# A change to a kernel

A Trainium2 kernel in raw Bass. Each change is traced through the code before it is run; then its result is given, and at the end why.

## The inputs

From the reference program:

~~~python
kernel_name = 'mk_xattn_ffn_d2_seqx_r4_82f186'
~~~

The reference program's inputs, by name, type and shape:

~~~text
x: float32 [4, 1024, 256]
ctx_1024: float32 [4, 77, 256]
mask_BxS2_ik0: int32 [4, 77]
L0_xattn_W_Q: float32 [256, 256]
L0_xattn_b_Q: float32 [256]
L0_xattn_W_K: float32 [256, 256]
L0_xattn_b_K: float32 [256]
L0_xattn_W_V: float32 [256, 256]
L0_xattn_b_V: float32 [256]
L0_xattn_W_O: float32 [256, 256]
L0_xattn_b_O: float32 [256]
L0_ffn_q_node_w: float32 [15, 256]
L0_ffn_q_node_b: float32 [15]
L0_ffn_q_w1: float32 [16, 256, 64]
L0_ffn_q_b1: float32 [16, 64]
L0_ffn_q_w2: float32 [16, 64, 256]
L0_ffn_q_b2: float32 [16, 256]
L0_ffn_k_node_w: float32 [15, 256]
L0_ffn_k_node_b: float32 [15]
L0_ffn_k_w1: float32 [16, 256, 64]
L0_ffn_k_b1: float32 [16, 64]
L0_ffn_k_w2: float32 [16, 64, 256]
L0_ffn_k_b2: float32 [16, 256]
L0_ffn_v_node_w: float32 [15, 256]
L0_ffn_v_node_b: float32 [15]
L0_ffn_v_w1: float32 [16, 256, 64]
L0_ffn_v_b1: float32 [16, 64]
L0_ffn_v_w2: float32 [16, 64, 256]
L0_ffn_v_b2: float32 [16, 256]
L1_xattn_q_w: float32 [256, 256]
L1_xattn_q_b: float32 [256]
L1_xattn_k_w: float32 [256, 256]
L1_xattn_k_b: float32 [256]
L1_xattn_v_w: float32 [256, 256]
L1_xattn_v_b: float32 [256]
L1_ffn_router_w: float32 [256, 8]
L1_ffn_router_b: float32 [8]
L1_ffn_w_c_fc: float32 [8, 256, 1024]
L1_ffn_b_c_fc: float32 [8, 1, 1024]
L1_ffn_w_gate: float32 [8, 256, 1024]
L1_ffn_b_gate: float32 [8, 1, 1024]
L1_ffn_w_c_proj: float32 [8, 1024, 256]
L1_ffn_b_c_proj: float32 [8, 1, 256]
~~~

## The kernel

This version passes the check below. Parts that the changes do not touch are left out, as marked.

~~~python
import concourse.bass as bass
from concourse import mybir
from contextlib import ExitStack
F32 = mybir.dt.float32
BF16 = mybir.dt.bfloat16
I32 = mybir.dt.int32
U32 = mybir.dt.uint32
ALU = mybir.AluOpType
ACT = mybir.ActivationFunctionType
AX = mybir.AxisListType
P = 128
B, SEQ, D = 4, 1024, 256
NT = B * SEQ // P
TPB = SEQ // P
GT = 4
DC = D // P
# ... lines 17 to 59 left out
def xattn_ffn_kernel(nc, x_in, ctx_in, mask_in, xa, ffn, moe, out):
    es = ExitStack()
    with es:
# ... lines 63 to 69 left out
        ident = sb("ident", [P, P])
# ... lines 71 to 81 left out
        wq = {L: sb(f"wq_{L}", [P, DC, D]) for L in "ac"}
        bq = {L: sb(f"bq_{L}", [P, DC]) for L in "ac"}
        bk = {L: sb(f"bk_{L}", [P, DC]) for L in "ac"}
        wo = sb("wo", [P, DC, D])
# ... lines 86 to 92 left out
        before = sb("before", [P, NT + 1, LEAVES3], BF16)
# ... lines 94 to 122 left out
        sorted_in, sorted_out = ([nc.dram_tensor(f"sorted_{d}{s}", [SET_ROWS, D], F32, kind="Internal").ap()
                                  for s in range(3)] for d in ("in", "out"))
        slots_in = nc.dram_tensor("slots_in", [SLOT_ROWS, D], F32, kind="Internal").ap()
        slots_out = nc.dram_tensor("slots_out", [EXPERTS * SLOTS, D], F32, kind="Internal").ap()
        with ExitStack() as r1:
# ... lines 128 to 137 left out
            sa = {
                "y": sb("y", [P, 2, D], scope=r1),
                "yT": sb("yT", [P, DC, GT * P], scope=r1),
                "qT": sb("qT", [P, 2, DC, GT * P], scope=r1),
# ... lines 142 to 146 left out
                "oT": sb("oT", [P, DC, P], scope=r1),
# ... lines 148 to 187 left out
        psO = pb("psO", [P, 512])
        psM = pb("psM", [P, 512])
# ... lines 190 to 199 left out
        N_ = {}
        for L in "ac":
            for n in ("yT_done", "yT_copied", "q_done", "q_copied", "scores_done", "shifted", "exp_done",
                      "prT_done", "prT_copied", "pv_done", "o_ready", "oT_done", "oT_copied", "wo_done",
                      "y_ready", "x_biased", "x_updated", "chain"):
                N_[L, n] = sem(f"{L}_{n}")
        for L in "bd":
# ... lines 207 to 210 left out
        for n in ("tr_done", "tr_copied", "scores_done", "bias_ready", "exp_done", "pT_done", "pT_copied", "pv_done",
                  "x_updated", "chain"):
# ... lines 213 to 228 left out
        def prep_sync(sp):
            sp.dma_start(ctx_sb[:], ctx_in.rearrange("b s d -> s b d")).then_inc(s_ctx, 16)
            for L in "ac":
                sp.dma_start(wk[L][:], xa[L]["wk"].rearrange("(c p) n -> p c n", p=P)).then_inc(s_w, 16)
                sp.dma_start(wv[L][:], xa[L]["wv"].rearrange("(c p) n -> p c n", p=P)).then_inc(s_w, 16)
                sp.dma_start(wq[L][:], xa[L]["wq"].rearrange("(c p) n -> p c n", p=P)).then_inc(s_w, 16)
            sp.dma_start(wo[:], xa["a"]["wo"].rearrange("(c p) n -> p c n", p=P)).then_inc(s_w, 16)
        def prep_loads_act(act):
            act.dma_start(x[:, 0:TPB, :], x_v[:, 0:TPB, :]).then_inc(s_x0, 16)
            for L in "ac":
                act.dma_start(bq[L][:], xa[L]["bq"]).then_inc(s_w, 16)
# ... lines 240 to 245 left out
        def prep_pool(pool):
            ch = Link(pool, s_poolc)
            ch(nc.gpsimd.memset(ident[:], 0.0))
            nc.gpsimd.affine_select(out=ident[:], in_=ident[:], compare_op=ALU.not_equal, fill=1.0, base=0,
                                    pattern=[[-1, P]], channel_multiplier=1).then_inc(s_ident, 1)
            ch(nc.gpsimd.memset(headsel[:], 1.0 / DK ** 0.5))
            ch(nc.gpsimd.affine_select(out=headsel[:], in_=headsel[:], compare_op=ALU.is_ge, fill=0.0, base=0,
                                       pattern=[[-DK, HH]], channel_multiplier=1))
            nc.gpsimd.affine_select(out=headsel[:], in_=headsel[:], compare_op=ALU.is_ge, fill=0.0, base=DK - 1,
                                    pattern=[[DK, HH]], channel_multiplier=-1).then_inc(s_hs, 1)
            nc.gpsimd.memset(mean128[:], 1.0 / P).then_inc(s_const, 1)
            for L in "ac":
                nc.gpsimd.memset(vb[L][:, :, :, DK:VW], 1.0).then_inc(s_const, 1)
            consts_pool(pool, ch)
            pool.wait_ge(s_hs, 1)
            key_blocks(pool, nc.gpsimd, "c", 2 * DC)
        def key_blocks(eng, e, L, copied):
            eng.wait_ge(p_kc, copied)
            for b in range(B):
                for j in range(DC):
                    e.tensor_tensor(
                        out=kb[L][:, b, j],
                        in0=kT[L][:, j, b * CTX:(b + 1) * CTX].unsqueeze(1).broadcast_to([P, HH, CTX]),
                        in1=headsel[:].unsqueeze(2).broadcast_to([P, HH, CTX]),
                        op=ALU.mult).then_inc(s_kb[L], 1)
        def prep_pe(pe):
            pe.wait_ge(s_ident, 1)
            pe.wait_ge(s_ctx, 16)
            for b in range(B):
                for c in range(DC):
                    i = nc.tensor.transpose(psS[:, c, 0, b * CTX:(b + 1) * CTX], ctx_sb[:, b, c * P:(c + 1) * P],
                                            ident[0:CTX, 0:CTX])
                    if b == B - 1:
                        i.then_inc(p_ctxT, 1)
            pe.wait_ge(s_w, 16 * N_W)
            pe.wait_ge(p_ctxTc, DC)
            for n, (L, j) in enumerate((L, j) for L in "ac" for j in range(DC)):
                for c in range(DC):
                    i = nc.tensor.matmul(psS[:, n // 2, n % 2, 0:B * CTX], wk[L][:, c, j * P:(j + 1) * P],
                                         ctxT[:, c, :], start=(c == 0), stop=(c == DC - 1))
                i.then_inc(p_k, 1)
            for n, (L, b) in enumerate((L, b) for L in "ac" for b in range(B)):
                if n >= 2:
                    pe.wait_ge(p_vc, n - 1)
                for c in range(DC):
                    i = nc.tensor.matmul(psT[0:CTX, n % 2, 0:D], ctxT[:, c, b * CTX:(b + 1) * CTX],
                                         wv[L][:, c, :], start=(c == 0), stop=(c == DC - 1))
                i.then_inc(p_v, 1)
        def prep_act(act):
            for c in range(DC):
                act.wait_ge(p_ctxT, c + 1)
                nc.scalar.copy(ctxT[:, c, :], psS[:, c, 0, 0:B * CTX]).then_inc(p_ctxTc, 1)
            act.wait_ge(s_w, 16 * N_W)
            for n, (L, j) in enumerate((L, j) for L in "ac" for j in range(DC)):
                act.wait_ge(p_k, n + 1)
                nc.scalar.activation(kT[L][:, j, :], psS[:, n // 2, n % 2, 0:B * CTX], ACT.Identity,
                                     bias=bk[L][:, j:j + 1]).then_inc(p_kc, 1)
        def prep_dve(dve):
            dve.wait_ge(s_mask, 16)
            nc.vector.tensor_scalar(neg[:].rearrange("p b s -> p (b s)"), mask_sb[:], 0, NEG,
                                    ALU.is_gt, ALU.mult).then_inc(s_neg, 1)
            dve.wait_ge(s_w, 16 * N_W)
            for n, (L, b) in enumerate((L, b) for L in "ac" for b in range(B)):
                dve.wait_ge(p_v, n + 1)
                nc.vector.tensor_tensor(
                    out=vb[L][:, b, :, 0:DK],
                    in0=psT[0:CTX, n % 2, 0:D].rearrange("p (h d) -> p h d", h=HEADS),
                    in1=bv_bc[L][:].rearrange("p (h d) -> p h d", h=HEADS), op=ALU.add).then_inc(p_vc, 1)
            dve.wait_ge(s_hs, 1)
            key_blocks(dve, nc.vector, "a", DC)
        def bodies(eng, step, chain=None, per=0):
            for k in range(STEPS):
                step(0, k, True, False)
            done = chain.base + chain.n if chain else 0
            with eng.Fori(1, B - 1) as b:
                if chain:
                    chain.restart(b * per + (done - per))
                for k in range(STEPS):
                    step(b, k, False, False)
                assert not chain or chain.n == per
            if chain:
# ... lines 327 to 375 stand in the diff
                        o = psS[:, k % 2, q, 0:HQ * CTX].rearrange("p (h s) -> p h s", h=HQ)
                        j = k % 2
                        lhs = sa["qT"][:, g, j, ((k // 2) % GT) * P:((k // 2) % GT + 1) * P]
                        m = nc.tensor.matmul(o, lhs, kb[L][:, b, j, q * HQ:(q + 1) * HQ, :],
                                             start=True, stop=(L == "a"))
                        if L == "c":
# ... lines 382 to 425 stand in the diff
                        if not (first and k < 2):
                            pe.wait_ge(N_[L, "prT_copied"], 2 * (n - 2) + q + 1)
                        for h in range(HQ):
# ... lines 429 to 434 stand in the diff
                        pe.wait_ge(N_[L, "o_ready"], n - 2)
                    bb = b if k >= 2 else b - 1
                    for h in range(HH):
# ... lines 438 to 461 stand in the diff
                n = STEPS * b + k
                if k - 1 < STEPS and not (first and k < 1):
# ... lines 464 to 479 stand in the diff
                    for q in range(2):
                        act.wait_ge(N_[L, "prT_done"], 2 * (n - 1) + q + 1)
# ... lines 482 to 493 stand in the diff
        def batch_rstd(ch):
            ch.wait()
            m_even, q_even, m_odd, q_odd = (stat[:, :, i] for i in (1, 2, 4, 5))
            v, t, r = nw[:, 0], nw[:, 1], rstd[:]
            ch.count(nc.vector.tensor_tensor(out=mean[:], in0=m_even, in1=m_odd, op=ALU.add))
            ch.count(nc.vector.tensor_tensor(out=t, in0=m_even, in1=m_odd, op=ALU.subtract))
            ch(nc.vector.tensor_tensor(out=v, in0=q_even, in1=q_odd, op=ALU.add))
            ch.count(nc.vector.tensor_scalar(mean[:], mean[:], 0.5, None, ALU.mult))
            ch(nc.vector.tensor_tensor(out=t, in0=t, in1=t, op=ALU.mult))
            ch(nc.vector.scalar_tensor_tensor(v, t, D / 4.0, v, ALU.mult, ALU.add))
            ch(nc.vector.tensor_scalar(v, v, 1.0 / D, EPS, ALU.mult, ALU.add))
            ch(nc.vector.tensor_scalar(r.bitcast(I32), v.bitcast(I32), -0.5, float(0x5F3759DF), ALU.mult, ALU.add))
            for _ in range(3):
                ch(nc.vector.tensor_tensor(out=t, in0=r, in1=r, op=ALU.mult))
                ch(nc.vector.scalar_tensor_tensor(t, t, -0.5, v, ALU.mult, ALU.mult))
                ch(nc.vector.scalar_tensor_tensor(r, t, 1.5, r, ALU.add, ALU.mult))
        LN_CHAIN = TPB + 8 + 9
        def normalise(dst, T, i):
            return nc.vector.tensor_scalar(dst, x[:, T, :], mean[:, i:i + 1], rstd[:, i:i + 1], ALU.subtract, ALU.mult)
        def xattn_dve(dve, L):
            ch = Link(dve, N_[L, "chain"])
            def norm_tile(b, g, i):
                T = GT * (2 * b + g) + i
                if not (isinstance(b, int) and b == 0 and g == 0 and i < 2):
                    dve.wait_ge(N_[L, "yT_done"], T - 1)
                normalise(sa["y"][:, i % 2, :], T, GT * (g % 2) + i).then_inc(N_[L, "y_ready"], 1)
            def step(b, k, first, last):
                n = STEPS * b + k
                if 3 <= k + (0 if first else 3) and k - 3 < STEPS:
                    par, tp, j = (k - 3) % 2, ((k - 3) // 2) % 2, (k - 3) % 2
                    dve.wait_ge(N_[L, "pv_done"], n - 2)
                    pv = psO[:, 0:HH * VW].rearrange("p (h d) -> p h d", h=HH)
                    ch(nc.vector.reciprocal(sa["rinv"][:, par, :], pv[:, :, DK]))
                    if j == 0 and not (first and k < 7):
                        dve.wait_ge(N_[L, "oT_done" if L == "a" else "x_updated"], TPB * b + (k - 3) // 2 - 1)
                    nc.vector.tensor_tensor(
# ... lines 530 to 535 stand in the diff
                    mx = sa["mx"][:, k % 2, :].rearrange("p (q h) -> p q h", q=2)
                    ch(nc.vector.tensor_reduce(mx, s, AX.X, ALU.max))
                    if not (first and k < 2):
                        dve.wait_ge(N_[L, "prT_done"], 2 * (n - 2) + 2)
                    nc.vector.tensor_tensor(
# ... lines 541 to 560 stand in the diff
                dve.wait_ge(N_["g", "x_updated"], NT)
            for T in range(TPB):
                tile_stats(ch, T, T)
# ... lines 564 to 569 stand in the diff
                with pool.Fori(0, NT) as T:
                    pool.wait_ge(N_["a", "y_ready"], T + 1)
                    nc.gpsimd.tensor_tensor(out=x[:, T, :], in0=x[:, T, :], in1=bo_bc[:], op=ALU.add)\
                        .then_inc(N_["a", "x_biased"], 1)
            else:
                with pool.Fori(0, NT // 2) as t2:
                    for u in range(2):
                        pool.wait_ge(N_["c", "o_ready"], 4 * t2 + 2 * u + 2)
                        nc.gpsimd.tensor_tensor(out=x[:, 2 * t2 + u, :], in0=x[:, 2 * t2 + u, :],
                                                in1=sa["o"][:, u, :], op=ALU.add).then_inc(N_["c", "x_updated"], 1)
        def route_sync(sp):
            sp.dma_start(nodew[:], ffn["node_w"].rearrange("(c p) n -> p c n", p=P)).then_inc(s_node, 16)
            sp.dma_start(nodeb[:], ffn["node_b"].partition_broadcast(P)).then_inc(s_node, 16)
            sp.dma_start(routerw[:], moe["router_w"].rearrange("(c p) n -> p c n", p=P)).then_inc(s_node, 16)
            sp.dma_start(routerb[:], moe["router_b"].partition_broadcast(P)).then_inc(s_node, 16)
            sp.wait_ge(s_zeros, 1)
            rows = zq[:, 0:ZR, :]
            n = P * ZR
            for buf in (*sorted_in, slots_in[0:SLOT_FILL, :]):
                for i in range(buf.shape[0] // n):
                    sp.dma_start(buf[i * n:(i + 1) * n, :].rearrange("(p r) d -> p r d", p=P), rows)\
                        .then_inc(s_zfill, 16)
        N_ZFILL = 16 * (3 * SET_ROWS + SLOT_FILL) // (P * ZR)
        def consts_pool(pool, ch):
            nc.gpsimd.memset(zq[:, 0:ZR, :], 0.0).then_inc(s_zeros, 1)
            ch(nc.gpsimd.memset(tri[:], 1.0))
            ch(nc.gpsimd.affine_select(out=tri[:], in_=tri[:], compare_op=ALU.is_ge, fill=0.0, base=0,
                                       pattern=[[1, P]], channel_multiplier=-1))
            ch(nc.gpsimd.memset(ones_bf[:], 1.0))
            ch(nc.gpsimd.memset(before[:, 0, :], 0.0))
            ch(nc.gpsimd.memset(ones_row[:], 1.0))
            for s in range(3):
                ch(nc.gpsimd.memset(set_leaf0[:, s, :], float(s % 2 * LEAVES)))
            ch(nc.gpsimd.iota(tile_row[:], pattern=[[P, SET_TILES]], base=0, channel_multiplier=0,
                              allow_small_or_imprecise_dtypes=True))
            ch(nc.gpsimd.iota(batch0[:], pattern=[[CAP, B]], base=0, channel_multiplier=0,
                              allow_small_or_imprecise_dtypes=True))
            ch(nc.gpsimd.iota(expert_id[:], pattern=[[1, EXPERTS]], base=0, channel_multiplier=0,
                              allow_small_or_imprecise_dtypes=True))
            nc.gpsimd.iota(trash[:], pattern=[[P * B, TOPK * TPB], [P, B]], base=ROW_TRASH, channel_multiplier=1,
                           allow_small_or_imprecise_dtypes=True).then_inc(s_tables, 1)
        def transposed_z(pe, L, T, k):
            for c in range(DC):
                m = nc.tensor.transpose(psT[:, k % 2, c * P:(c + 1) * P], zq[:, T, c * P:(c + 1) * P], ident[:])
            m.then_inc(N_[L, "zT_done"], 1)
        def route_pe(pe, L, w, width, wait_w):
            wait_w(pe)
            def scores(b, k, first):
                T = TPB * b + k
                pe.wait_ge(N_[L, "zT_copied"], T + 1)
                if k == 0 and not first:
                    pe.wait_ge(N_[L, "scores_used"], b)
                for c in range(DC):
                    m = nc.tensor.matmul(psO[:, k * width:(k + 1) * width], zT_of[L][:, k % 2, c, :], w[:, c, :],
                                         start=(c == 0), stop=(c == DC - 1))
                m.then_inc(N_[L, "node_done"], 1)
            def body(b, first):
                for k in range(TPB):
                    T = TPB * b + k
                    pe.wait_ge(N_[L, "z_ready"], T + 1)
                    if not (first and k < 2):
                        pe.wait_ge(N_[L, "zT_copied"], T - 1)
                    transposed_z(pe, L, T, k)
                    if k:
                        scores(b, k - 1, first)
                scores(b, TPB - 1, first)
            for b in range(B):
                body(b, b == 0)
        def route_act(act, L):
            def body(b, first):
                for k in range(TPB):
                    T = TPB * b + k
                    act.wait_ge(N_[L, "zT_done"], T + 1)
                    if not (first and k < 2):
                        act.wait_ge(N_[L, "node_done"], T - 1)
                    nc.scalar.copy(zT_of[L][:, k % 2], psT[:, k % 2, 0:D].rearrange("p (c t) -> p c t", c=DC))\
                        .then_inc(N_[L, "zT_copied"], 1)
            body(0, True)
            with act.Fori(1, B) as b:
                body(b, False)
# ... lines 650 to 656 left out
        def tree_dve(dve):
# ... lines 658 to 660 left out
            dve.wait_ge(N_["a", "x_updated"], NT)
            dve.wait_ge(s_tables, 1)
            ch(nc.vector.tensor_scalar(nodeb[:], nodeb[:], -1.0, None, ALU.mult))
            def body(b, first):
                route_norm(dve, ch, "b", b)
                dve.wait_ge(N_["b", "node_done"], TPB * (b + 1))
                ch(nc.vector.tensor_tensor(
                    out=bits[:].rearrange("p (t n) -> p t n", t=TPB),
                    in0=psO[:, 0:TPB * NODES3].rearrange("p (t n) -> p t n", t=TPB),
# ... lines 670 to 672 left out
                ch.count(nc.vector.tensor_scalar(p1[:, :, 0], bv[:, :, 0], -1.0, 1.0, ALU.mult, ALU.add))
# ... lines 674 to 685 left out
                for k in range(TPB):
                    T = TPB * b + k
                    i = nc.vector.tensor_tensor(out=before[:, T + 1, :], in0=before[:, T, :], in1=onehot[:, T, :], op=ALU.add)
# ... lines 689 to 700 left out
            ch(nc.vector.tensor_scalar(cnt_i[:], psO[:, 0:LEAVES3], float(P - 1), None, ALU.add))
            ch(nc.vector.tensor_scalar(cnt_i[:], cnt_i[:], 7, 7, ALU.arith_shift_right, ALU.logical_shift_left))
            ch(nc.vector.tensor_copy(padded[:], cnt_i[:]))
            for s in range(3):
                r = slice(s * LEAVES, (s + 1) * LEAVES)
                ch(nc.vector.tensor_tensor_scan(incl[:, r], ones_row[:, 0:LEAVES], padded[:, r], 0.0, ALU.mult, ALU.add))
            ch(nc.vector.tensor_tensor(out=base[:], in0=incl[:], in1=padded[:], op=ALU.subtract))
            ch(nc.vector.tensor_scalar(base[:], base[:], -1.0, None, ALU.add))
            for b in range(B):
                dve.wait_ge(N_["b", "rank_done"], 2 + b)
                r = psS[:, b // 2, b % 2, 0:TPB * LEAVES3].rearrange("p (t m) -> p t m", t=TPB)
                ch(nc.vector.tensor_tensor(out=rowt[:], in0=r, in1=base[:].unsqueeze(1).broadcast_to([P, TPB, LEAVES3]),
                                           op=ALU.add))
                ch(nc.vector.tensor_tensor(out=rowt[:], in0=rowt[:], in1=onehot[:, b * TPB:(b + 1) * TPB, :], op=ALU.mult))
                ch(nc.vector.tensor_reduce(rowf[:], rowt[:].rearrange("p t (s l) -> p s t l", s=3), AX.X, ALU.add))
# ... lines 716 to 719 left out
            ch(nc.vector.tensor_reduce(leaff[:], ends[:], AX.X, ALU.add))
            ch(nc.vector.tensor_scalar(leaff[:], leaff[:], float(LEAVES - 1), None, ALU.min))
            nc.vector.tensor_tensor(out=leaf_i[:].rearrange("p (s t) -> p s t", s=3), in0=leaff[:],
                                    in1=set_leaf0[:], op=ALU.add).then_inc(s_leaf, 1)
        def rank_pe(pe):
            pe.wait_ge(N_["b", "scores_used"], B)
            nc.tensor.matmul(psO[:, 0:LEAVES3], ones_bf[:], before[:, NT, :], start=True, stop=True)\
# ... lines 727 to 787 left out
        def ffn_sync(sp):
# ... lines 789 to 795 left out
            sp.wait_ge(N_["a", "x_updated"], NT)
# ... lines 797 to 826 left out
        def ffn_pe(pe):
            def step(it, u, first, last):
                i = it * FS + u
                if u < FS:
# ... lines 831 to 834 left out
                    for c in range(DC):
                        m = nc.tensor.transpose(psT[:, u % 2, c * P:(c + 1) * P], zt[:, u, c * P:(c + 1) * P], ident[:])
# ... lines 837 to 854 left out
        def ffn_act(act):
            def step(it, u, first, last):
                i = it * FS + u
                if u < FS:
# ... lines 859 to 861 left out
                    nc.scalar.copy(zT[:, u % 2], psT[:, u % 2, 0:D].rearrange("p (c t) -> p c t", c=DC))\
# ... lines 863 to 866 left out
                    nc.scalar.copy(w1s[:, u % WS, :], w1_of[:, bass.ds(r, 1), :].rearrange("p o n -> p (o n)"))
                    nc.scalar.copy(w2s[:, u % WS, :], w2_of[:, bass.ds(r, 1), :].rearrange("p o n -> p (o n)"))\
# ... lines 869 to 873 left out
        def ffn_dve(dve):
            def step(it, u, first, last):
                i = it * FS + u
                if u - 1 < FS and not (first and u < 1):
# ... lines 878 to 881 left out
                    nc.vector.tensor_scalar(hT[0:LEAF_W, (u - 1) % 2, :], psS[0:LEAF_W, 0, (u - 1) % 2, 0:P],
                                            w1s[0:LEAF_W, v, DC * LEAF_W:DC * LEAF_W + 1], 0.0, ALU.add, ALU.max)\
# ... lines 884 to 907 left out
        def sa_pe(pe):
            def transpose_tile(src, count_free):
                if count_free is not None:
                    pe.wait_ge(N_["g", "tr_copied"], count_free)
                for c in range(DC):
                    m = nc.tensor.transpose(psM[:, c * P:(c + 1) * P], src[:, c * P:(c + 1) * P], ident[:])
                m.then_inc(N_["g", "tr_done"], 1)
            def step(b, k, first, last):
                n = TPB * b + k
                if k < TPB:
# ... lines 918 to 926 left out
                    if k == 0 and not last:
                        pe.wait_ge(s_kgath, 16 * TPB * (b + 2))
                    transpose_tile(kg[:, k, :], 2 * n + TPB + 1)
                    if not (last and k == TPB - 1):
# ... lines 931 to 933 left out
                if k - 1 < TPB and not (first and k < 1):
                    pe.wait_ge(N_["g", "exp_done"], n)
                    for h in range(2):
                        if not (first and k < 2):
                            pe.wait_ge(N_["g", "pT_copied"], 2 * (n - 2) + h + 1)
                        for q in range(4):
                            m = nc.tensor.transpose(psT[:, h, q * P:(q + 1) * P],
                                                    pg[:, (k - 1) % 2, (4 * h + q) * P:(4 * h + q + 1) * P], ident[:])
                        m.then_inc(N_["g", "pT_done"], 1)
                if k - 2 < TPB and not (first and k < 2):
                    pe.wait_ge(N_["g", "pT_copied"], 2 * (n - 2) + 2)
                    if not (first and k < 3):
                        pe.wait_ge(N_["g", "x_updated"], n - 2)
# ... lines 947 to 949 left out
                    for q in range(8):
                        m = nc.tensor.matmul(psO[:, 0:D], pgT[:, k % 2, q, :], vg[:, bb % 2, q, :],
# ... lines 952 to 959 left out
        def sa_act(act):
            def copy_key(b, k, n):
                act.wait_ge(N_["g", "tr_done"], n)
                nc.scalar.copy(kTs[:, b % 2, :, k * P:(k + 1) * P],
                               psM[:, 0:D].rearrange("p (c t) -> p c t", c=DC)).then_inc(N_["g", "tr_copied"], 1)
            def copy_query(par, n):
                act.wait_ge(N_["g", "tr_done"], n)
                nc.scalar.copy(qTs[:, par], psM[:, 0:D].rearrange("p (c t) -> p c t", c=DC))\
                    .then_inc(N_["g", "tr_copied"], 1)
            def step(b, k, first, last):
                n = TPB * b + k
                if k - 1 < TPB and not (first and k < 1):
# ... lines 972 to 974 left out
                    nc.scalar.activation(pg[:, (k - 1) % 2, :], psS[:, (k - 1) % 2].rearrange("p h s -> p (h s)"),
                                         ACT.Exp, bias=nmax[:, (k - 1) % 2:(k - 1) % 2 + 1], scale=SA_SCALE,
                                         accum_out=psum_exp[:, (k - 1) % 4:(k - 1) % 4 + 1])\
                        .then_inc(N_["g", "exp_done"], 1)
                if k < TPB:
                    copy_key(b + 1, k, 2 * n + TPB + 2)
                    if not (last and k == TPB - 1):
                        copy_query((k + 1) % 2, 2 * n + TPB + 3)
                if k - 1 < TPB and not (first and k < 1):
                    if not (first and k < 3):
                        act.wait_ge(N_["g", "pv_done"], n - 2)
                    for h in range(2):
                        act.wait_ge(N_["g", "pT_done"], 2 * (n - 1) + h + 1)
                        nc.scalar.copy(pgT[:, (k - 1) % 2, 4 * h:4 * h + 4, :],
# ... lines 989 to 993 left out
        def sa_dve(dve):
            ch = Link(dve, N_["g", "chain"])
            def step(b, k, first, last):
# ... lines 997 to 1006 left out
                if k - 2 < TPB and not (first and k < 2):
# ... lines 1008 to 1010 left out
                    nc.vector.scalar_tensor_tensor(x[:, T, :], psO[:, 0:D], rsum[:, k % 2:k % 2 + 1], x[:, T, :],
                                                   ALU.mult, ALU.add).then_inc(N_["g", "x_updated"], 1)
# ... lines 1013 to 1021 left out
        def topk_dve(dve):
            ch = Link(dve, N_["d", "chain"])
            dve.wait_ge(N_["c", "x_updated"], NT)
            dve.wait_ge(s_node, 16 * 4)
            def body(b):
                route_norm(dve, ch, "d", b)
                dve.wait_ge(N_["d", "node_done"], TPB * (b + 1))
                nc.vector.tensor_tensor(
                    out=logit[:, bass.ds(b * TPB, TPB), :],
                    in0=psO[:, 0:TPB * EXPERTS].rearrange("p (t e) -> p t e", t=TPB),
                    in1=routerb[:].unsqueeze(1).broadcast_to([P, TPB, EXPERTS]), op=ALU.add)\
# ... lines 1033 to 1054 left out
            for q in range(TOPK * TPB - 1):
                i = nc.vector.tensor_tensor(out=ohb[:, q + 1], in0=ohb[:, q], in1=ohs[:, q], op=ALU.add)
# ... lines 1057 to 1061 left out
            ch(nc.vector.tensor_scalar(prob[:, 0, :], prob[:, 1, :], 1.0, None, ALU.add))
            ch(nc.vector.reciprocal(prob[:, 0, :], prob[:, 0, :]))
            ch(nc.vector.tensor_tensor(out=prob[:, 1, :], in0=prob[:, 1, :], in1=prob[:, 0, :], op=ALU.mult))
            for k in range(TOPK):
                ch.count(nc.vector.tensor_scalar(xrow[:, k * TPB:(k + 1) * TPB],
                                                 choice[:, :, k].rearrange("p (b t) -> p t b", b=B),
                                                 float(SLOTS), -1.0, ALU.mult, ALU.add))
            ch.wait()
            ch(nc.vector.tensor_tensor(out=xrow[:], in0=xrow[:], in1=batch0[:].unsqueeze(1).broadcast_to([P, TOPK * TPB, B]),
                                       op=ALU.add))
# ... lines 1072 to 1074 left out
            ch(nc.vector.tensor_reduce(rankf[:], rankt[:], AX.X, ALU.add))
            ch(nc.vector.scalar_tensor_tensor(xrow[:], rankf[:], float(CAP), xrow[:], ALU.min, ALU.add))
# ... lines 1077 to 1080 left out
            nc.vector.tensor_tensor(out=write_i[:], in0=xrow[:], in1=trash[:], op=ALU.add).then_inc(s_rows, 1)
# ... lines 1082 to 1100 left out
        def moe_sync(sp):
# ... lines 1102 to 1113 left out
            sp.wait_ge(N_["c", "x_updated"], NT)
# ... lines 1115 to 1124 left out
        def moe_pe(pe):
            NB = len(BLOCKS)
            def transposes(t, q, blk, first):
                if blk == 0:
                    pe.wait_ge(s_xload[q], 32 * (t + 1))
                for i in range(blk * 4, min(blk * 4 + 4, ROWT)):
# ... lines 1131 to 1134 left out
                    for c in range(DC):
                        m = nc.tensor.transpose(psT[:, i % 2, c * P:c * P + r], xr[0:r, q, i, c * P:(c + 1) * P], ident[0:r, 0:r])
                    m.then_inc(N_["e", "xT_done"], 1)
            def outputs(t, q, blk, first):
                for i in range(blk * 4, min(blk * 4 + 4, ROWT)):
# ... lines 1140 to 1146 left out
                    po = (psO, psM)[i % 2]
# ... lines 1148 to 1151 left out
            def body(t, first, last):
                for q in range(2):
                    for blk, (c0, w) in enumerate(BLOCKS):
# ... lines 1155 to 1159 left out
                        for m_ in range(HCH):
# ... lines 1161 to 1171 left out
                            if m_ == 4:
# ... lines 1173 to 1175 left out
                                elif not last:
                                    transposes(t + 1, 0, 0, False)
                if last:
# ... lines 1179 to 1182 left out
        def moe_act(act):
            NB = len(BLOCKS)
            def copies(t, q, blk):
                for i in range(blk * 4, min(blk * 4 + 4, ROWT)):
# ... lines 1187 to 1189 left out
                    nc.scalar.copy(xT[:, (q * NB + blk) % 2, :, (i % 4) * P:(i % 4) * P + r],
# ... lines 1191 to 1195 left out
            def body(t, first, last):
                for q in range(2):
                    for blk, (c0, w) in enumerate(BLOCKS):
                        pos = q * NB + blk
                        for m_ in range(HCH):
# ... lines 1201 to 1204 left out
                            nc.scalar.activation(hb[:, m_ % 2, 0:w], psS[:, m_ % 2, 0, 0:w], ACT.Identity,
                                                 bias=bcg[:, q, m_:m_ + 1]).then_inc(N_["e", "h_ready"], 1)
# ... lines 1207 to 1215 left out
                            if m_ == 4:
# ... lines 1217 to 1219 left out
                                elif not last:
                                    copies(t + 1, 0, 0)
                if last:
# ... lines 1223 to 1225 left out
        def moe_dve(dve):
            NB = len(BLOCKS)
            def outputs(t, q, blk, first):
                for i in range(blk * 4, min(blk * 4 + 4, ROWT)):
# ... lines 1230 to 1235 left out
                    nc.vector.tensor_tensor(out=yo[0:r, i % YS, :], in0=(psO, psM)[i % 2][0:r, 0:D], in1=bp[0:r, q, :],
                                            op=ALU.add).then_inc(N_["e", "o_copied"], 1)
            def body(t, first, last):
                for q in range(2):
                    for blk, (c0, w) in enumerate(BLOCKS):
                        pos = q * NB + blk
                        for m_ in range(HCH):
# ... lines 1243 to 1247 left out
                            nc.vector.scalar_tensor_tensor(hg[:, m_ % 2, 0:w], psS[:, m_ % 2, 1, 0:w],
                                                           bcg[:, q, HCH + m_:HCH + m_ + 1], hb[:, m_ % 2, 0:w],
                                                           ALU.add, ALU.mult).then_inc(N_["e", "gated"], 1)
# ... lines 1251 to 1253 left out
                if last:
                    outputs(t, 1, NB - 1, False)
            turns(dve, body)
            with dve.Fori(0, NT // GS) as g:
                for u in range(GS):
                    T = g * GS + u
                    dve.wait_ge(s_yload[u], 32 * (g + 1))
                    ch_fin = nc.vector.scalar_tensor_tensor(x[:, T, :], yg[:, u, 0, :], prob[:, 0, bass.ds(T, 1)], x[:, T, :],
                                                            ALU.mult, ALU.add)
                    ch_fin.then_inc(s_half, 1)
                    dve.wait_ge(s_half, T + 1)
                    nc.vector.scalar_tensor_tensor(x[:, T, :], yg[:, u, 1, :], prob[:, 1, bass.ds(T, 1)], x[:, T, :],
                                                   ALU.mult, ALU.add).then_inc(s_fin, 1)
# ... lines 1267 to 1340 left out
def kernel(**inputs):
# ... lines 1342 to 1346 left out
    def dram(name, a=None):
        a = np.ascontiguousarray(inputs[name] if a is None else a)
        arrays[f"in_{name}"] = a
        return nc.dram_tensor(f"in_{name}", a.shape, mybir.dt.from_np(a.dtype), kind="ExternalInput").ap()
    def weight(k, name, transposed=False):
# ... lines 1352 to 1354 left out
        if k in ("bq", "bk"):
            a = a.reshape(DC, P).T
        return dram(name, a)
    xa = {
        "a": {k: weight(k, f"L0_xattn_{n}") for k, n in (("wq", "W_Q"), ("bq", "b_Q"), ("wk", "W_K"), ("bk", "b_K"),
                                                    ("wv", "W_V"), ("bv", "b_V"), ("wo", "W_O"), ("bo", "b_O"))},
        "c": {k: weight(k, f"L1_xattn_{n}", transposed=True)
              for k, n in (("wq", "q_w"), ("bq", "q_b"), ("wk", "k_w"), ("bk", "k_b"), ("wv", "v_w"), ("bv", "v_b"))},
# ... lines 1363 to 1384 left out
    out = nc.dram_tensor("out", x_in.shape, F32, kind="ExternalOutput").ap()
# ... lines 1386 to 1388 left out
~~~

## The check

Each version is built for the chip and then run in the instruction-level simulator with its race detector on. The run must end, and the outputs must be finite and agree with the reference within bounds. A version can fail by a data race, a semaphore race, a deadlock, NaN or inf, wrong values, a read of memory that it has not written, or a refusal by the build. The simulator fills memory that was never written with NaN and refuses most reads of bytes that still belong to an earlier tile.

## Change 1, to the kernel above

~~~diff
--- before.py
+++ after.py
@@ -327,49 +327,48 @@
                 chain.restart(done + (B - 2) * per)
             for k in range(STEPS + DRAIN):
                 step(B - 1, k, False, True)
-        def front_use(k):
-            return {1: [(1, "y", 0)], 3: [(0, "y", 1), (1, "y", 2)], 5: [(0, "y", 3), (1, "q", 0)],
-                    7: [(0, "q", 1)]}.get(k % 8, [])
-        def front_pe(pe, L, b, g, kind, i):
-            G = 2 * b + g
-            if kind == "y":
-                T = GT * G + i
+        def query_piece(f):
+            return f % 2, (f - GT) // 2
+        def piece_copied(pe, L, G, f):
+            if f < GT:
+                pe.wait_ge(N_[L, "yT_copied"], GT * G + f + 1)
+            else:
+                pe.wait_ge(N_[L, "q_copied"], GT * G + (f - GT) + 1)
+        def front_pe(pe, L, G, f, first=False):
+            if f < GT:
+                T = GT * G + f
                 pe.wait_ge(N_[L, "y_ready"], T + 1)
+                if not first:
+                    piece_copied(pe, L, G if f else G - 1, (f - 1) % 8)
                 for c in range(DC):
-                    m = nc.tensor.transpose(psM[:, c * P:(c + 1) * P], sa["y"][:, i % 2, c * P:(c + 1) * P], ident[:])
+                    m = nc.tensor.transpose(psM[:, c * P:(c + 1) * P], sa["y"][:, f % 2, c * P:(c + 1) * P], ident[:])
                 m.then_inc(N_[L, "yT_done"], 1)
             else:
-                pe.wait_ge(N_[L, "yT_copied"], GT * G + GT)
+                j, h = query_piece(f)
+                piece_copied(pe, L, G, f - 1)
                 for c in range(DC):
-                    m = nc.tensor.matmul(psM[:], wq[L][:, c, i * P:(i + 1) * P], sa["yT"][:, c, :],
+                    m = nc.tensor.matmul(psM[:, 0:2 * P], wq[L][:, c, j * P:(j + 1) * P],
+                                         sa["yT"][:, c, h * 2 * P:(h + 1) * 2 * P],
                                          start=(c == 0), stop=(c == DC - 1))
                 m.then_inc(N_[L, "q_done"], 1)
-        def front_act(act, L, b, g, kind, i):
-            G = 2 * b + g
-            if kind == "y":
-                T = GT * G + i
-                act.wait_ge(N_[L, "yT_done"], T + 1)
-                nc.scalar.copy(sa["yT"][:, :, i * P:(i + 1) * P],
+        def front_act(act, L, G, g2, f):
+            if f < GT:
+                act.wait_ge(N_[L, "yT_done"], GT * G + f + 1)
+                nc.scalar.copy(sa["yT"][:, :, f * P:(f + 1) * P],
                                psM[:, 0:D].rearrange("p (c t) -> p c t", c=DC)).then_inc(N_[L, "yT_copied"], 1)
             else:
-                act.wait_ge(N_[L, "q_done"], 2 * G + i + 1)
-                nc.scalar.activation(sa["qT"][:, g % 2, i, :], psM[:], ACT.Identity,
-                                     bias=bq[L][:, i:i + 1]).then_inc(N_[L, "q_copied"], 1)
+                j, h = query_piece(f)
+                act.wait_ge(N_[L, "q_done"], GT * G + (f - GT) + 1)
+                nc.scalar.activation(sa["qT"][:, g2, j, h * 2 * P:(h + 1) * 2 * P], psM[:, 0:2 * P], ACT.Identity,
+                                     bias=bq[L][:, j:j + 1]).then_inc(N_[L, "q_copied"], 1)
         def xattn_pe(pe, L):
-            def m_free(front_y, front_q, outs):
-                if front_y is not None:
-                    pe.wait_ge(N_[L, "yT_copied"], front_y)
-                if front_q is not None:
-                    pe.wait_ge(N_[L, "q_copied"], front_q)
-                if outs is not None:
-                    pe.wait_ge(N_[L, "x_updated"], outs)
             def step(b, k, first, last):
                 n = STEPS * b + k
                 drain = k >= STEPS
                 if not drain:
                     g = k // 8
-                    if k % 8 == 0:
-                        pe.wait_ge(N_[L, "q_copied"], 2 * (2 * b + g) + 2)
+                    if k % 4 == 0:
+                        pe.wait_ge(N_[L, "q_copied"], GT * (2 * b + g) + (2 if k % 8 == 0 else 4))
                     if not (first and k < 2):
                         pe.wait_ge(N_[L, "shifted"], n - 1)
                     for q in range(2):
@@ -382,44 +381,18 @@
                             m = nc.tensor.matmul(o, mean128[:], neg[:, b, :].unsqueeze(1).broadcast_to([P, HQ, CTX]),
                                                  start=False, stop=True)
                     m.then_inc(N_[L, "scores_done"], 1)
-                fronts = [] if (last and k >= 8) else front_use(k)
-                def slot(s):
-                    for sl, kind, i in fronts:
-                        if sl == s:
-                            G = 2 * b + k // 8 + 1
-                            if kind == "y" and i > 0:
-                                m_free(GT * G + i, None, None)
-                            if kind == "q" and i == 1:
-                                m_free(None, 2 * G + 1, None)
-                            if L == "a" and not (first and k < 7):
-                                m_free(None, None, TPB * b + (k - 1 - 6) // 2 + 1)
-                            front_pe(pe, L, b, k // 8 + 1, kind, i)
-                    if L == "a" and k % 2 == 0 and not (first and k < 6) :
-                        T = TPB * b + (k - 6) // 2
-                        if s == 0:
-                            if not (last and k >= 10):
-                                G = 2 * b + (k - 1) // 8 + 1
-                                kk = (k - 1) % 8
-                                if kk == 7:
-                                    m_free(None, 2 * G + 2, None)
-                                elif kk == 5:
-                                    m_free(None, 2 * G + 1, None)
-                                else:
-                                    m_free(GT * G + (1 if kk == 1 else 3), None, None)
-                            if not (first and k < 8):
-                                m_free(None, None, T)
-                            pe.wait_ge(N_[L, "o_ready"], 2 * T + 2)
-                            for c in range(DC):
-                                m = nc.tensor.transpose(psM[:, c * P:(c + 1) * P],
-                                                        sa["o"][:, ((k - 6) // 2) % 2, c * P:(c + 1) * P], ident[:])
-                            m.then_inc(N_[L, "oT_done"], 1)
-                        else:
-                            pe.wait_ge(N_[L, "oT_copied"], T + 1)
-                            for c in range(DC):
-                                m = nc.tensor.matmul(psM[:, 0:D], sa["oT"][:, c, :], wo[:, c, :],
-                                                     start=(c == 0), stop=(c == DC - 1))
-                            m.then_inc(N_[L, "wo_done"], 1)
-                slot(0)
+                out_tile = L == "a" and k % 2 == 0 and not (first and k < 6)
+                T = TPB * b + (k - 6) // 2
+                if out_tile:
+                    pe.wait_ge(N_[L, "o_ready"], 2 * T + 2)
+                    if not (last and k >= 9):
+                        piece_copied(pe, L, 2 * b + (k - 1) // 8 + 1, (k - 1) % 8)
+                    else:
+                        pe.wait_ge(N_[L, "x_updated"], T)
+                    for c in range(DC):
+                        m = nc.tensor.transpose(psM[:, c * P:(c + 1) * P],
+                                                sa["o"][:, ((k - 6) // 2) % 2, c * P:(c + 1) * P], ident[:])
+                    m.then_inc(N_[L, "oT_done"], 1)
                 if k - 1 < STEPS and not (first and k < 1):
                     pe.wait_ge(N_[L, "exp_done"], n)
                     for q in range(2):
@@ -429,6 +402,12 @@
                             m = nc.tensor.transpose(psT[0:CTX, q, h * P:(h + 1) * P],
                                                     sa["pr"][:, (k - 1) % 2, q * HQ + h, :], ident[:])
                         m.then_inc(N_[L, "prT_done"], 1)
+                if not (last and k >= 8):
+                    if out_tile:
+                        pe.wait_ge(N_[L, "oT_copied"], T + 1)
+                    elif L == "a" and not (first and k < 7):
+                        pe.wait_ge(N_[L, "x_updated"], TPB * b + (k - 7) // 2 + 1)
+                    front_pe(pe, L, 2 * b + k // 8 + 1, k % 8)
                 if k - 2 < STEPS and not (first and k < 2):
                     pe.wait_ge(N_[L, "prT_copied"], 2 * (n - 2) + 2)
                     if not (first and k < 3):
@@ -438,24 +417,25 @@
                         m = nc.tensor.matmul(psO[:, h * VW:(h + 1) * VW], sa["prT"][:, k % 2, h, :],
                                              vb[L][:, bb, (k % 2) * HH + h, :], start=True, stop=True)
                     m.then_inc(N_[L, "pv_done"], 1)
-                slot(1)
+                if out_tile:
+                    if not (last and k >= 8):
+                        piece_copied(pe, L, 2 * b + k // 8 + 1, k % 8)
+                    else:
+                        pe.wait_ge(N_[L, "oT_copied"], T + 1)
+                    for c in range(DC):
+                        m = nc.tensor.matmul(psM[:, 0:D], sa["oT"][:, c, :], wo[:, c, :],
+                                             start=(c == 0), stop=(c == DC - 1))
+                    m.then_inc(N_[L, "wo_done"], 1)
             if L == "a":
                 pe.wait_ge(s_ident, 1)
             else:
                 pe.wait_ge(N_["g", "tr_copied"], TPB + 2 * NT)
-            for i in range(GT):
-                if i:
-                    m_free(i, None, None)
-                front_pe(pe, L, 0, 0, "y", i)
-            for i in range(DC):
-                if i:
-                    m_free(None, 1, None)
-                front_pe(pe, L, 0, 0, "q", i)
+            for f in range(8):
+                front_pe(pe, L, 0, f, f == 0)
             pe.wait_ge(s_kb[L], B * DC)
             pe.wait_ge(p_vc, 2 * B)
             pe.wait_ge(s_const, 3)
             pe.wait_ge(s_neg, 1)
-            pe.wait_ge(N_[L, "q_copied"], DC)
             bodies(pe, step)
         def xattn_act(act, L):
             def step(b, k, first, last):
@@ -464,16 +444,10 @@
                     act.wait_ge(N_[L, "shifted"], n)
                     pr = sa["pr"][:, (k - 1) % 2].rearrange("p h s -> p (h s)")
                     nc.scalar.activation(pr, pr, ACT.Exp).then_inc(N_[L, "exp_done"], 1)
-                def slot(s):
-                    for sl, kind, i in ([] if (last and k >= 8) else front_use(k)):
-                        if sl == s:
-                            front_act(act, L, b, k // 8 + 1, kind, i)
-                    if s == 0 and L == "a" and k % 2 == 0 and not (first and k < 6):
-                        T = TPB * b + (k - 6) // 2
-                        act.wait_ge(N_[L, "oT_done"], T + 1)
-                        nc.scalar.copy(sa["oT"][:], psM[:, 0:D].rearrange("p (c t) -> p c t", c=DC))\
-                            .then_inc(N_[L, "oT_copied"], 1)
-                slot(0)
+                if L == "a" and k % 2 == 0 and not (first and k < 6):
+                    act.wait_ge(N_[L, "oT_done"], TPB * b + (k - 6) // 2 + 1)
+                    nc.scalar.copy(sa["oT"][:], psM[:, 0:D].rearrange("p (c t) -> p c t", c=DC))\
+                        .then_inc(N_[L, "oT_copied"], 1)
                 if k - 1 < STEPS and not (first and k < 1):
                     if not (first and k < 3):
                         act.wait_ge(N_[L, "pv_done"], n - 2)
@@ -482,12 +456,11 @@
                         nc.scalar.copy(sa["prT"][:, (k - 1) % 2, q * HQ:(q + 1) * HQ, :],
                                        psT[0:CTX, q, :].rearrange("p (h t) -> p h t", h=HQ))\
                             .then_inc(N_[L, "prT_copied"], 1)
-                slot(1)
+                if not (last and k >= 8):
+                    front_act(act, L, 2 * b + k // 8 + 1, (k // 8 + 1) % 2, k % 8)
             act.wait_ge(s_w, 16 * N_W)
-            for i in range(GT):
-                front_act(act, L, 0, 0, "y", i)
-            for i in range(DC):
-                front_act(act, L, 0, 0, "q", i)
+            for f in range(8):
+                front_act(act, L, 0, 0, f)
             bodies(act, step)
         def tile_stats(ch, T, i):
             ch.count(nc.vector.bn_stats(stat[:, i, :], x[:, T, :]))
@@ -530,6 +503,12 @@
                         out=sa["o"][:, tp, j * P:(j + 1) * P].rearrange("p (h d) -> p h d", h=HH),
                         in0=pv[:, :, 0:DK], in1=sa["rinv"][:, par, :].unsqueeze(2).broadcast_to([P, HH, DK]),
                         op=ALU.mult).then_inc(N_[L, "o_ready"], 1)
+                if L == "a" and k % 2 == 1 and not (first and k < 7):
+                    T = TPB * b + (k - 7) // 2
+                    dve.wait_ge(N_[L, "wo_done"], T + 1)
+                    dve.wait_ge(N_[L, "x_biased"], T + 1)
+                    nc.vector.tensor_tensor(out=x[:, T, :], in0=psM[:, 0:D], in1=x[:, T, :], op=ALU.add)\
+                        .then_inc(N_[L, "x_updated"], 1)
                 if k < STEPS:
                     dve.wait_ge(N_[L, "scores_done"], n + 1)
                     s = psS[:, k % 2, :, 0:HQ * CTX].rearrange("p q (h s) -> p q h s", h=HQ)
@@ -541,20 +520,14 @@
                         out=sa["pr"][:, k % 2].rearrange("p (q h) s -> p q h s", q=2), in0=s,
                         in1=mx.unsqueeze(3).broadcast_to([P, 2, HQ, CTX]), op=ALU.subtract)\
                         .then_inc(N_[L, "shifted"], 1)
-                if L == "a" and k % 2 == 1 and not (first and k < 7):
-                    T = TPB * b + (k - 7) // 2
-                    dve.wait_ge(N_[L, "wo_done"], T + 1)
-                    dve.wait_ge(N_[L, "x_biased"], T + 1)
-                    nc.vector.tensor_tensor(out=x[:, T, :], in0=psM[:, 0:D], in1=x[:, T, :], op=ALU.add)\
-                        .then_inc(N_[L, "x_updated"], 1)
                 if k < TPB and not last:
                     if L == "a" and k == 0:
                         dve.wait_ge(s_x, 16)
                     tile_stats(ch, TPB * (b + 1) + k, k)
                 if k == TPB - 1 and not last:
                     batch_rstd(ch)
-                if k % 8 < GT and not (last and k >= 8):
-                    norm_tile(b, k // 8 + 1, k % 8)
+                if (k + 1) % 8 < GT and not (last and k + 1 >= 8):
+                    norm_tile(b, (k + 1) // 8 + 1, (k + 1) % 8)
             if L == "a":
                 dve.wait_ge(s_x0, 16)
             else:
@@ -564,6 +537,7 @@
             batch_rstd(ch)
             for i in range(GT):
                 norm_tile(0, 0, i)
+            norm_tile(0, 1, 0)
             bodies(dve, step, ch, per=2 * STEPS + LN_CHAIN)
         def xattn_pool(pool, L):
             if L == "a":
~~~

### Trace

1. Hunks in order.
 - `front_use` is removed. `query_piece` and `piece_copied` are added. `front_pe`/`front_act` now work on piece f = 0..7 of group G. Query products are now `psM[:, 0:256]`, four per group. These touch psM, y, yT, qT, `q_done` and `q_copied`.
 - PE `step`: the `q_copied` wait moves to k%4==0, `m_free` and `slot` are removed, and the o transpose precedes the prT transposes.
 - PE: one front piece is issued per step, after the prT transposes.
 - PE: the `wo` product goes at the step's end. The prologue is eight pieces, and the `q_copied` wait of DC is dropped.
 - ACT `step`: the oT copy follows exp and `front_act` comes last. The prologue is eight pieces.
 - DVE: the x add moves before the scores reduce, and normalisation runs one step earlier.
 - DVE prologue: `norm_tile(0, 1, 0)` is added.

2. Step sizes. `T = TPB * b + (k - 6) // 2` with n = STEPS*b+k and o_ready 2T+2 fits STEPS = 16, two half-head steps for each of 8 tiles. The DRAIN constant is left out. The unchanged final tile add needs k = 21, and this schedule needs no later step.

3. Query pieces. f=4,5,6,7 give (j,h) = (0,0),(1,0),(0,1),(1,1). Piece (j,h) writes `qT[:, g2, j, h*256:(h+1)*256]`. Scores at k%8 = 0..3 read columns 0..255, so h=0; at 4..7 they read 256..511, so h=1. Is the wait high enough? At k%8==0, `q_copied` ≥ 4G+2 covers f=4 and 5. At k%8==4, 4G+4 covers all four. For G=0 the values are 2 and 4; for G=7 they are 30 and 32. The removed final prologue wait is replaced by the wait of 2 at k=0.

4. qT and yT reuse. The front at step k prepares G=2b+k//8+1 with g2=(k//8+1)%2, while scores read g=k//8, the other half. The last scores of G-2 precede these matmuls, and ACT has already waited for their `shifted` before exp. yT columns 0..127 are rewritten at f=0 of G, after ACT waited for `q_done` = 4G at f=7 of G-1. f=4 waits for `yT_copied` ≥ 4G+4, so every column is written first.

5. Tile production. DVE normalises piece (k+1)%8 at step k. Trips at b=0: prologue T=0..3 and 4; k=0,1,2 give T=5,6,7; k=7..10 give 8..11; k=15 gives g=3, T=12. Next b=1, k=0 gives T=13. At b=2, k=15 gives T=28, and b=3, k=0..2 give 29..31. No tile is skipped or doubled, so `y_ready` ≥ T+1 names the right tile.

6. Does an early normalise use wrong statistics? T=8 at k=7 comes after `batch_rstd(ch)` in the same step and uses index 0. T=12 at k=15 uses index 4*(3%2)+0=4, from that same batch. Tiles 5..7 are normalised at k ≤ 2, before mean and rstd are replaced. The rstd chain ends in a waiting `ch`, which has later tokens than the counted mean write. The extra normalise adds no chain token, so `per=2 * STEPS + LN_CHAIN` still fits.

7. y has two slots. T=4 in the prologue waits `yT_done` ≥ 3, so tile 2 has been read from slot 0. T=6 at k=1 waits for 5, supplied by PE step 0. T=7 at k=2 waits for 6, from PE step 1. T=12 waits for 11, from PE step 10. Each supply lies in an earlier step.

8. psM in an even step of layer a. Middle trip b=1, k=6: T=8. The o transpose waits `piece_copied(…, 3, 5)`, which is `q_copied` ≥ 14, so ACT has read the k=5 piece. The front waits `oT_copied` ≥ 9. The wo product waits piece (3,6), `q_copied` ≥ 15. DVE then reads psM at k=7, and PE's k=7 front waits `x_updated` ≥ 8+0+1=9. Every change of writer is closed.

9. Boundaries. b=1, k=0: T=5, previous piece G=2, f=7, so the wait is `q_copied` ≥ 12, matching b=0, k=15. k=1 waits `x_updated` ≥ 8-3+1=6, covering T=5. b=0, k=6 (first out tile) waits piece (1,5), 6. Last batch, k=8: piece (7,7), 32; no front follows, so wo waits `oT_copied`. k=10 waits `x_updated` ≥ T, so the previous add has read psM. k=16,18,20 are the same. Front f=0 of any later G waits `q_copied` ≥ 4G.

10. oT is one buffer. Its next writer waits for the next `oT_done`, whose transpose PE issues only after waits that reach the previous `x_updated` (directly, or through the k-1 front). That add waited for `wo_done`, so the product finished reading. Before each wo read, the front or the else branch waits `oT_copied` ≥ T+1.

11. Does the order on the queues close a cycle? Even step k: PE's o transpose needs `o_ready` 2T+2 = n-4, made at DVE step k-2, and the piece from ACT step k-1. ACT k does exp first, needing DVE k-1, then oT; PE's prT transposes need that exp but nothing later from ACT k. PE's front then needs `oT_copied`, which ACT gives before its prT copies. PE's pv needs the prT copies of ACT k-1; those of ACT k need the prT transposes and the pv of PE k-1, all already issued. ACT's front copy comes after, and wo waits for it. No cycle.

12. Odd step k: PE's front waits for the add in DVE step k. DVE first needs `pv_done` from PE k-1 and, for j==0, `oT_done` from PE k-1. The add needs `wo_done`, the end of PE k-1, and `x_biased`, whose pool work needs an old `y_ready`. None needs PE step k. PE k-1's pv wants `o_ready` from DVE k-1, which depends on PE k-2. Even if the add were placed after scores, PE issues scores before its front. This hang suspicion fails.

13. x rows. Pool adds bias to T only after `y_ready` ≥ T+1, so the earlier normalise has finished reading. DVE's add waits for `x_biased` ≥ T+1. Next-batch statistics read rows whose bias cannot start yet. In layer c pool's add waits for `o_ready` of that tile, later on the same DVE queue than its normalise.

14. Bank conflicts and legality. ACT's last psM read precedes wo through `piece_copied` or `oT_copied`, and DVE reads only after `wo_done`. The Trainium skill (PSUM page) names simultaneous engine accesses to one bank and quadrant as a collision; these waits separate them. The products are 256 fp32 columns, half a bank. Each c=0 start clears bits where no other group is open, since psM's prior group has stopped and been read. For layer c the opening `tr_copied` wait hands psM over, and out_tile is false.

15. Weighing: no fault was found. The riskiest new access is the wo product overwriting psM right after a front piece, closed by `piece_copied(pe, L, 2 * b + k // 8 + 1, k % 8)`. Next is PE's odd front against DVE's read, closed by the `x_updated` wait. The forecast is a pass; small risk remains in omitted lines.

Verdict before the run: it passes the check (chance of passing: 92 in 100).

### Result

The version passed the check.

## Why change 1 passed

A near version failed with a data race:

~~~text
PsumBankConflict: PSUM bank conflict (core 0): Activation READ(psM) and the earlier PE WRITE(psM) both use PSUM bank 7, partitions 0-31, and nothing orders them: the earlier instruction is PE instruction #150 and engine Activation is only synchronized with PE instructions through #148.
Prior Instruction I-10777 :  PE Matmult out=[dt.float32@psM_set+384:[[512, 128], [1, 128]]] in=[dt.float32@ident_set:[[128, 128], [1, 128]], dt.float32@o_set+128:[[512, 128], [1, 128]]] start_tensor_calc=True stop_tensor_calc=True is_transpose=True tile_size=(128, 128) tile_position=(0, 0)  update:S[a_oT_done]++1
[cut]
~~~

From that version to this one (the hunks that bear on the fault; 4 others are left out):

~~~diff
--- before.py
+++ after.py
@@ -330,12 +330,15 @@
         def query_piece(f):
             return f % 2, (f - GT) // 2
+        def piece_copied(pe, L, G, f):
+            if f < GT:
+                pe.wait_ge(N_[L, "yT_copied"], GT * G + f + 1)
+            else:
+                pe.wait_ge(N_[L, "q_copied"], GT * G + (f - GT) + 1)
         def front_pe(pe, L, G, f, first=False):
             if f < GT:
                 T = GT * G + f
                 pe.wait_ge(N_[L, "y_ready"], T + 1)
-                if f:
-                    pe.wait_ge(N_[L, "yT_copied"], T)
-                elif not first:
-                    pe.wait_ge(N_[L, "q_copied"], GT * G)
+                if not first:
+                    piece_copied(pe, L, G if f else G - 1, (f - 1) % 8)
                 for c in range(DC):
                     m = nc.tensor.transpose(psM[:, c * P:(c + 1) * P], sa["y"][:, f % 2, c * P:(c + 1) * P], ident[:])
@@ -382,14 +382,14 @@
                                                  start=False, stop=True)
                     m.then_inc(N_[L, "scores_done"], 1)
-                if not (last and k >= 8):
-                    front_pe(pe, L, 2 * b + k // 8 + 1, k % 8)
                 out_tile = L == "a" and k % 2 == 0 and not (first and k < 6)
                 T = TPB * b + (k - 6) // 2
                 if out_tile:
                     pe.wait_ge(N_[L, "o_ready"], 2 * T + 2)
-                    if not (first and k < 8):
-                        pe.wait_ge(N_[L, "oT_copied"], T)
+                    if not (last and k >= 9):
+                        piece_copied(pe, L, 2 * b + (k - 1) // 8 + 1, (k - 1) % 8)
+                    else:
+                        pe.wait_ge(N_[L, "x_updated"], T)
                     for c in range(DC):
-                        m = nc.tensor.transpose(psM[:, D + c * P:D + (c + 1) * P],
+                        m = nc.tensor.transpose(psM[:, c * P:(c + 1) * P],
                                                 sa["o"][:, ((k - 6) // 2) % 2, c * P:(c + 1) * P], ident[:])
                     m.then_inc(N_[L, "oT_done"], 1)
@@ -403,4 +403,10 @@
                                                     sa["pr"][:, (k - 1) % 2, q * HQ + h, :], ident[:])
                         m.then_inc(N_[L, "prT_done"], 1)
+                if not (last and k >= 8):
+                    if out_tile:
+                        pe.wait_ge(N_[L, "oT_copied"], T + 1)
+                    elif L == "a" and not (first and k < 7):
+                        pe.wait_ge(N_[L, "x_updated"], TPB * b + (k - 7) // 2 + 1)
+                    front_pe(pe, L, 2 * b + k // 8 + 1, k % 8)
                 if k - 2 < STEPS and not (first and k < 2):
                     pe.wait_ge(N_[L, "prT_copied"], 2 * (n - 2) + 2)
@@ -438,9 +445,7 @@
                     pr = sa["pr"][:, (k - 1) % 2].rearrange("p h s -> p (h s)")
                     nc.scalar.activation(pr, pr, ACT.Exp).then_inc(N_[L, "exp_done"], 1)
-                if not (last and k >= 8):
-                    front_act(act, L, 2 * b + k // 8 + 1, (k // 8 + 1) % 2, k % 8)
                 if L == "a" and k % 2 == 0 and not (first and k < 6):
                     act.wait_ge(N_[L, "oT_done"], TPB * b + (k - 6) // 2 + 1)
-                    nc.scalar.copy(sa["oT"][:], psM[:, D:2 * D].rearrange("p (c t) -> p c t", c=DC))\
+                    nc.scalar.copy(sa["oT"][:], psM[:, 0:D].rearrange("p (c t) -> p c t", c=DC))\
                         .then_inc(N_[L, "oT_copied"], 1)
                 if k - 1 < STEPS and not (first and k < 1):
@@ -452,4 +457,6 @@
                                        psT[0:CTX, q, :].rearrange("p (h t) -> p h t", h=HQ))\
                             .then_inc(N_[L, "prT_copied"], 1)
+                if not (last and k >= 8):
+                    front_act(act, L, 2 * b + k // 8 + 1, (k // 8 + 1) % 2, k % 8)
             act.wait_ge(s_w, 16 * N_W)
             for f in range(8):
~~~

psM is a single bank (bank 7 in the near message), shared by front pieces, o transposes and `wo` products. The fragile spot is an even step in layer a, where PE could start the o transpose while ACT still reads a front piece.

The line that holds it is `piece_copied(pe, L, 2 * b + (k - 1) // 8 + 1, (k - 1) % 8)` before that transpose. At b=0, k=6 it waits for `q_copied` ≥ 6. The current front piece now follows `pe.wait_ge(N_[L, "oT_copied"], T + 1)`, and the `wo` product waits for that piece's copy. ACT reads in the same order: oT first, piece last.

The near version issued `front_pe` first, then wrote the o transpose to `psM[:, D + c * P:D + (c + 1) * P]` after waiting only for `o_ready` and an older `oT_copied`. Nothing made PE wait for ACT's read of the piece.

The message names PE #150, the transpose at `psM_set+384` that updates `a_oT_done`, against an ACT read synchronized only through #148. The read is likely the front copy, since the oT copy waits for `oT_done`. Other columns do not help: the Trainium skill's PSUM page makes a collision a matter of bank and quadrant, disjoint columns included, and the message agrees by naming the bank and partitions.

On a chip. No chip run of this version is shown, and a pass in the simulator leaves that open.

The trace in hindsight. The forecast was right. Step 8 decided it: at b=1, k=6 the waits are `q_copied` ≥ 14, `oT_copied` ≥ 9 and `q_copied` ≥ 15, then `x_updated` ≥ 9 at k=7, all confirmed on recount. Step 9 covers the batch edges, and steps 11 and 12 the queue order.

Step 15 ranked the `wo` product as the riskiest access; the near run failed at the o transpose, which step 8 had closed.

Step 2 leaned on the omitted DRAIN, and step 6 on the omitted `Link` class for what its counted and waiting calls order. The pass settles both for the simulator's check.

To carry over. When several uses of one PSUM bank are reordered between PE, ACT and DVE, check before each PE write that the previous reader of the bank has signalled completion, even if the columns differ.
